# Hand-synchronised five-engine pipeline for masked multi-head attention and a sign-weight FFN over 16 batches, in raw Bass

A Trainium2 kernel in raw Bass, reviewed for correctness before it was run.

## The reference

~~~python
import numpy as np
import jax
import jax.numpy as jnp
def _softmax(x, axis=-1):
    return jax.nn.softmax(x, axis=axis)
def _gelu(x):
    return jax.nn.gelu(x, approximate=True)
def _silu(x):
    return jax.nn.silu(x)
def _sigmoid(x):
    return jax.nn.sigmoid(x)
def _layernorm(x, axis=-1, eps=1e-05):
    m = jnp.mean(x, axis=axis, keepdims=True)
    v = jnp.var(x, axis=axis, keepdims=True)
    return (x - m) / jnp.sqrt(v + eps)
def _scatter_add(tgt, idx, src, axis=0):
    return tgt.at[idx].add(src)
def _segment_sum(src, seg, n):
    return jax.ops.segment_sum(src, seg, n)
kernel_name = 'mk_adaln_ffn_d1_seqx_r8_7691d2'
def setup_inputs(seed: int=0):
    np.random.seed(seed)
    _w = jnp.asarray
    def _rec_inputs():
        import jax
        import jax.numpy as jnp
        _rk = jax.random.key(seed)
        x = 7.22e-05 + 1 * jax.random.normal(jax.random.fold_in(_rk, 1), (16, 128, 256), jnp.float32)
        _lenS = 128 - jax.random.randint(jax.random.fold_in(_rk, 7), (16,), 0, max(1, 128 // 4) + 1, jnp.int32)
        _lenS2 = 128 - jax.random.randint(jax.random.fold_in(_rk, 8), (16,), 0, max(1, 128 // 4) + 1, jnp.int32)
        cond_2048 = jax.random.bernoulli(jax.random.fold_in(_rk, 11), 0.5063, (16, 256)).astype(jnp.float32)
        return (x, cond_2048)
    x, cond_2048 = _rec_inputs()
    def _L0_cond_setup():
        import jax, jax.numpy as jnp
        import numpy as np
        NH = 8
        NEG = -1e+30
        key = jax.random.key(seed)
        k1, k2, k3, k4 = jax.random.split(key, 4)
        B, D, T = (4, 128, 256)
        x = jax.random.normal(k1, (B, D, T), dtype=jnp.float32)
        mask = jax.random.randint(k2, (B, T), 0, 2).astype(jnp.float32)
        lim = float(np.sqrt(6.0 / (D + D)))
        Wq = jax.random.uniform(k3, (D, D), dtype=jnp.float32, minval=-lim, maxval=lim)
        Wo = jax.random.uniform(k4, (D, D), dtype=jnp.float32, minval=-lim, maxval=lim)
        return {'x': x, 'mask': mask, 'Wq': Wq, 'Wo': Wo}
    _L0_cond_all = _L0_cond_setup()
    _L0_cond_in = {k: v for k, v in _L0_cond_all.items() if k in ('Wq', 'Wo')}
    del _L0_cond_all
    def _L0_ffn_setup():
        import jax, jax.numpy as jnp
        import numpy as np
        @jax.custom_vjp
        def ste_sign(x):
            return jnp.sign(x)
        def _ste_fwd(x):
            return (jnp.sign(x), None)
        def _ste_bwd(_, g):
            return (g,)
        ste_sign.defvjp(_ste_fwd, _ste_bwd)
        D_MODEL = 256
        D_HIDDEN = 1024
        key = jax.random.key(seed)
        k_x, k_up, k_dn = jax.random.split(key, 3)
        x = jax.random.normal(k_x, (2, 256, D_MODEL), dtype=jnp.float32)
        up_weight = jax.random.normal(k_up, (D_HIDDEN, D_MODEL), dtype=jnp.float32) * 0.02
        down_weight = jax.random.normal(k_dn, (D_MODEL, D_HIDDEN), dtype=jnp.float32) * 0.02
        up_scale = jnp.ones((D_HIDDEN,), dtype=jnp.float32)
        down_scale = jnp.ones((D_MODEL,), dtype=jnp.float32)
        output_scale = jnp.ones((1,), dtype=jnp.float32)
        return {'x': x, 'up_weight': up_weight, 'down_weight': down_weight, 'up_scale': up_scale, 'down_scale': down_scale, 'output_scale': output_scale}
    _L0_ffn_all = _L0_ffn_setup()
    _L0_ffn_in = {k: v for k, v in _L0_ffn_all.items() if k in ('up_weight', 'down_weight', 'up_scale', 'down_scale', 'output_scale')}
    del _L0_ffn_all
    return {'x': x, 'cond_2048': cond_2048, 'L0_cond_Wq': _L0_cond_in['Wq'], 'L0_cond_Wo': _L0_cond_in['Wo'], 'L0_ffn_up_weight': _L0_ffn_in['up_weight'], 'L0_ffn_down_weight': _L0_ffn_in['down_weight'], 'L0_ffn_up_scale': _L0_ffn_in['up_scale'], 'L0_ffn_down_scale': _L0_ffn_in['down_scale'], 'L0_ffn_output_scale': _L0_ffn_in['output_scale']}
def reference(x, cond_2048, L0_cond_Wq, L0_cond_Wo, L0_ffn_up_weight, L0_ffn_down_weight, L0_ffn_up_scale, L0_ffn_down_scale, L0_ffn_output_scale):
    import jax
    import jax.numpy as jnp
    def _L0_cond_ref(x, mask, Wq, Wo):
        import jax, jax.numpy as jnp
        import numpy as np
        NH = 8
        NEG = -1e+30
        B, D, T = x.shape
        dk = D // NH
        scale = 1.0 / jnp.sqrt(jnp.asarray(dk, x.dtype))
        xt = jnp.transpose(x, (0, 2, 1))
        q = xt @ Wq.T
        qh = q.reshape(B, T, NH, dk).transpose(0, 2, 1, 3)
        scores = scale * jnp.einsum('bhqd,bhkd->bhqk', qh, qh)
        cmask = mask[:, None, None, :]
        rmask = mask[:, None, :, None]
        logits = (scores * cmask + (1.0 - cmask) * NEG) * rmask
        attn = jax.nn.softmax(logits, axis=-1)
        ctx = jnp.einsum('bhqk,bhkd->bhqd', attn, qh)
        ctx = ctx.transpose(0, 2, 1, 3).reshape(B, T, D)
        out = ctx @ Wo.T
        return jnp.transpose(out, (0, 2, 1))
    def _L0_ffn_ref(x, up_weight, down_weight, up_scale, down_scale, output_scale):
        import jax, jax.numpy as jnp
        import numpy as np
        @jax.custom_vjp
        def ste_sign(x):
            return jnp.sign(x)
        def _ste_fwd(x):
            return (jnp.sign(x), None)
        def _ste_bwd(_, g):
            return (g,)
        ste_sign.defvjp(_ste_fwd, _ste_bwd)
        D_MODEL = 256
        D_HIDDEN = 1024
        up_w = ste_sign(up_weight)
        down_w = ste_sign(down_weight)
        hidden = jnp.einsum('bsd,hd->bsh', x, up_w) * up_scale
        hidden = jax.nn.relu(hidden)
        out = jnp.einsum('bsh,dh->bsd', hidden, down_w) * down_scale
        return out * output_scale
    x = x + _L0_ffn_ref(_L0_cond_ref(x, cond_2048, L0_cond_Wq, L0_cond_Wo), L0_ffn_up_weight, L0_ffn_down_weight, L0_ffn_up_scale, L0_ffn_down_scale, L0_ffn_output_scale)
    return x
_drawn_inputs = setup_inputs
def setup_inputs(seed=0):
    import zlib
    import numpy as np
    out = dict(_drawn_inputs(seed))
    spreads = {'L0_ffn_up_scale': (1.0, 0.2), 'L0_ffn_down_scale': (1.0, 0.2)}
    factors = {}
    for name, (base, spread) in spreads.items():
        noise = np.random.default_rng([zlib.crc32(name.encode()), seed]).standard_normal(out[name].shape)
        drawn = base * np.exp(spread * noise) if base else spread * noise
        out[name] = jnp.asarray(drawn.astype(out[name].dtype))
    for name, factor in factors.items():
        out[name] = (out[name] * factor).astype(out[name].dtype)
    return out
~~~

## The kernel

A first version; none has passed the check yet.

The kernel streams sixteen batches through a software pipeline. While batch b is exponentiated and attended, row maxima are taken for batch b+1, and batch b+2 is projected, split into three bf16 parts and re-stacked through DRAM. Scores are one bf16 matmul over 97 or 99 stacked rows, which carry the hi/mid/lo products, the mask term and the negated row maximum. The FFN runs one pair of batches behind, in float32r with a hi/lo split. All ordering is by explicit semaphores, with a rolled loop of four slots per trip.

~~~python
from contextlib import ExitStack
import concourse.bass as bass
from concourse import mybir
F32 = mybir.dt.float32
F32R = mybir.dt.float32r
BF16 = mybir.dt.bfloat16
ACT = mybir.ActivationFunctionType
ALU = mybir.AluOpType
AX_X = mybir.AxisListType.X
B, D, T = 16, 128, 256
NH = 8
DK = D // NH
HID = 1024
P = 128
TT = T // P
HT = HID // P
HALF = NH // 2
SCALE = DK ** -0.5
NEG = -1e30 / SCALE
BLOCKS = 2 * T // 32
RING = 4
ROW_MID, ROW_HI, ROW_R, ROW_LO, ROW_NEG = 0, DK, 2 * DK, 2 * DK + 1, 3 * DK + 1
ROWS = 3 * DK + 2
K_MASKED = 6 * DK + 1
K_ALL = K_MASKED + 2
class Slot:
    def __init__(self, turn, j):
        self.turn, self.j = turn, j
        self.b = turn * RING + (2 + j)
        self.odd = j % 2 == 1
        self.pair = turn * 2 + j // 2
        self.pair_buf = (j // 2) % 2
    def batch(self, d):
        n = 2 + self.j + d
        return self.turn * RING + n, n % RING, self.turn + n // RING
def attention_ffn(nc, x, mask, wq_by_head, wq_by_dim, wo_t, up_t, down_t, up_scale, down_scale,
                  output_scale, out):
    parts = nc.dram_tensor("parts_dram", (B, ROWS, NH * T), BF16, kind="Internal").ap()
    ctx = ExitStack()
    with ctx:
        def sb(name, shape, dt=F32):
            return ctx.enter_context(nc.sbuf_tensor(name, shape, dt))
        def pb(name):
            return ctx.enter_context(nc.psum_tensor(name, [P, 512], F32))
        def sem(name):
            return ctx.enter_context(nc.semaphore(name))
        x_all = sb("x_all", [P, B, T])
        mask_all = sb("mask_all", [P, B, T])
        out_all = sb("out_all", [P, B, T])
        wq_h = sb("wq_h", [P, D])
        wq_d = sb("wq_d", [P, D])
        wo_pad = sb("wo_pad", [P, 2, D])
        up_raw = sb("up_raw", [P, TT, HID])
        down_raw = sb("down_raw", [P, HT, T])
        up_sign = sb("up_sign", [P, TT, HID], F32R)
        down_sign = sb("down_sign", [P, HT, T], F32R)
        up_sc = sb("up_sc", [P, HT])
        down_sc = sb("down_sc", [P, T])
        out_sc = sb("out_sc", [P, 1])
        out_scale = sb("out_scale", [P, T])
        ident = sb("ident", [P, P], BF16)
        mask16 = sb("mask16", [B, T])
        r16 = sb("r16", [B, T], BF16)
        neg16 = sb("neg16", [B, T], BF16)
        x_masked = [sb(f"x_masked{i}", [P, T]) for i in range(2)]
        x_copy = [sb(f"x_copy{i}", [P, T]) for i in range(2)]
        q_parts = [sb(f"q_parts{i}", [P, 3, T], BF16) for i in range(2)]
        q_rest = sb("q_rest", [P, T])
        key_stack = [sb(f"key_stack{i}", [P, NH, T], BF16) for i in range(RING)]
        query_stack = [sb(f"query_stack{i}", [P, NH, T], BF16) for i in range(RING)]
        v_ones = [sb(f"v_ones{i}", [P, TT, NH, 32]) for i in range(2)]
        maxima = sb("maxima", [P, 2, HALF, TT])
        neg_max = sb("neg_max", [P, 2, 2, HALF * TT], BF16)
        neg_max_rows = [sb(f"neg_max_rows{i}", [2 * HALF * TT, P], BF16) for i in range(2)]
        probs = sb("probs", [P, NH, TT * T])
        turned_context = sb("turned_context", [P, 2 * T])
        inverse_sums = sb("inverse_sums", [P, BLOCKS])
        normal_context = sb("normal_context", [P, 2 * T])
        context = sb("context", [P, 2, T])
        o_hi = [sb(f"o_hi{i}", [P, TT, 2, D], F32R) for i in range(2)]
        o_lo = [sb(f"o_lo{i}", [P, TT, 2, D], F32R) for i in range(2)]
        hidden = sb("hidden", [P, HT, 2 * D])
        hid_hi = sb("hid_hi", [P, HT, 2 * D], F32R)
        hid_lo = sb("hid_lo", [P, HT, 2 * D], F32R)
        ps_exp = [pb(f"ps_exp{i}") for i in range(2)]
        ps_max = [pb(f"ps_max{i}") for i in range(2)]
        ps_ctx = pb("ps_ctx")
        ps_proj = pb("ps_proj")
        ps_up = pb("ps_up")
        ps_down = pb("ps_down")
        ps_neg_max = ps_proj[0:2 * HALF * TT, 0:P // 2].bitcast(BF16)
        weights_loaded, wo_loaded = sem("weights_loaded"), sem("wo_loaded")
        x_first, x_rest = sem("x_first"), sem("x_rest")
        mask_loaded, mask_stored = sem("mask_loaded"), sem("mask_stored")
        ffn_loaded, scales_loaded = sem("ffn_loaded"), sem("scales_loaded")
        parts_stored = sem("parts_stored")
        stack_loaded = [sem(f"stack_loaded{i}") for i in range(RING)]
        max_loaded = [sem(f"max_loaded{i}") for i in range(2)]
        out_stored = sem("out_stored")
        zeroed, constants_set = sem("zeroed"), sem("constants_set")
        ident_zeroed, ident_made = sem("ident_zeroed"), sem("ident_made")
        x_masked_ready, x_prepared = sem("x_masked_ready"), sem("x_prepared")
        hid_lo_done, out_ready = sem("hid_lo_done"), sem("out_ready")
        projected, max_scored, exp_scored = sem("projected"), sem("max_scored"), sem("exp_scored")
        max_turned, attended, out_projected = sem("max_turned"), sem("attended"), sem("out_projected")
        up_done, down_done = sem("up_done"), sem("down_done")
        signs_made = sem("signs_made")
        q_hi_done, v_done, max_copied = sem("q_hi_done"), sem("v_done"), sem("max_copied")
        exp_done, o_hi_done, relu_done = sem("exp_done"), sem("o_hi_done"), sem("relu_done")
        mask_rows_made = sem("mask_rows_made")
        scale_made = sem("scale_made")
        q_rest_done, q_mid_done, q_lo_done = sem("q_rest_done"), sem("q_mid_done"), sem("q_lo_done")
        maxed, max_hi_done, max_split = sem("maxed"), sem("max_hi_done"), sem("max_split")
        context_turned, inverted, normalised = sem("context_turned"), sem("inverted"), sem("normalised")
        context_done, o_lo_done = sem("context_done"), sem("o_lo_done")
        hid_hi_done, scaled = sem("hid_hi_done"), sem("scaled")
        block = ctx.enter_context(nc.Block())
        def pipeline(engine, first, slot, last):
            first()
            for j in (-2, -1):
                slot(Slot(0, j), attends_before=j == -1, ffn=False, ahead1=True, ahead2=True)
            with engine.Fori(0, (B - RING) // RING) as turn:
                for j in range(RING):
                    slot(Slot(turn, j), attends_before=True, ffn=True, ahead1=True, ahead2=True)
            for j in (0, 1):
                slot(Slot((B - RING) // RING, j), attends_before=True, ffn=True, ahead1=j == 0, ahead2=False)
            last()
        @block.sync
        def _(sp):
            def load_parts(b, r):
                def rows(at, n, twice=False):
                    src = parts[b, at:at + n, :]
                    if twice:
                        src = bass.AP(src.tensor, src.offset, [[0, 2], [NH * T, n], [1, NH * T]])
                    return src
                key, query, done = key_stack[r], query_stack[r], stack_loaded[r]
                sp.dma_start(key[0:2 * DK, :, :], rows(ROW_MID, DK, True)).then_inc(done, 16)
                sp.dma_start(query[0:4 * DK, :, :], rows(ROW_MID, 2 * DK, True)).then_inc(done, 16)
                sp.dma_start(key[2 * DK:4 * DK, :, :], rows(ROW_HI, DK, True)).then_inc(done, 16)
                sp.dma_start(key[4 * DK:5 * DK, :, :], rows(ROW_HI, DK)).then_inc(done, 16)
                sp.dma_start(query[4 * DK:5 * DK, :, :], rows(ROW_LO, DK)).then_inc(done, 16)
                sp.dma_start(key[5 * DK:K_MASKED, :, :], rows(ROW_LO, DK + 1)).then_inc(done, 16)
                sp.dma_start(query[5 * DK:K_MASKED, :, :], rows(ROW_HI, DK + 1)).then_inc(done, 16)
            def store_parts(b, i):
                dst = parts[b, 0:2 * DK, :].rearrange("(s d) (h t) -> (d h) s t", s=2, h=NH)
                sp.wait_ge(q_hi_done, b + 1)
                sp.wait_ge(q_mid_done, b + 1)
                sp.dma_start(dst, q_parts[i][:, 0:2, :]).then_inc(parts_stored, 16)
                dst = parts[b, ROW_LO:ROW_LO + DK, :].rearrange("d (h t) -> (d h) t", h=NH)
                sp.wait_ge(q_lo_done, b + 1)
                sp.dma_start(dst, q_parts[i][:, 2, :]).then_inc(parts_stored, 16)
            def load_maxima(b, r, half):
                sp.wait_ge(max_copied, b * 2 + (half + 1))
                sp.dma_start(query_stack[r][K_MASKED:K_ALL, half * HALF:(half + 1) * HALF, :],
                             neg_max_rows[half][:, :]).then_inc(max_loaded[half], 16)
            def first():
                sp.dma_start(x_all[:, 0:2, :], x[0:2].rearrange("b p t -> p b t")).then_inc(x_first, 16)
                sp.dma_start(mask_all[:, 0:2, :], mask[0:2, :].partition_broadcast(P)).then_inc(x_first, 16)
                sp.dma_start(mask16[:, :], mask).then_inc(mask_loaded, 16)
                sp.dma_start(wq_h[:, :], wq_by_head).then_inc(weights_loaded, 16)
                sp.dma_start(wq_d[:, :], wq_by_dim).then_inc(weights_loaded, 16)
                sp.wait_ge(mask_rows_made, 1)
                for row, rows in ((ROW_R, r16), (ROW_NEG, neg16)):
                    for h in range(NH):
                        sp.dma_start(parts[:, row, h * T:(h + 1) * T], rows[:, :]).then_inc(mask_stored, 16)
                sp.wait_ge(mask_stored, 2 * NH * 16)
                for b in range(2):
                    store_parts(b, b)
                    sp.wait_ge(parts_stored, 32 * (b + 1))
                    if b == 0:
                        sp.wait_ge(constants_set, 1)
                    load_parts(b, b)
                sp.dma_start(x_all[:, 2:B, :], x[2:B].rearrange("b p t -> p b t")).then_inc(x_rest, 16)
                sp.dma_start(mask_all[:, 2:B, :], mask[2:B, :].partition_broadcast(P)).then_inc(x_rest, 16)
                load_maxima(0, 0, 0)
                sp.wait_ge(zeroed, 1)
                for j in range(HALF):
                    sp.dma_start(wo_pad[32 * j:32 * j + DK, :, :],
                                 wo_t.rearrange("(g j d) o -> j d g o", g=2, j=HALF)[j]).then_inc(wo_loaded, 16)
                sp.dma_start(up_raw[:, :, :], up_t.rearrange("(k p) n -> p k n", p=P)).then_inc(ffn_loaded, 16)
                sp.dma_start(down_raw[:, :, :], down_t.rearrange("(k p) n -> p k n", p=P)).then_inc(ffn_loaded, 16)
                sp.dma_start(up_sc[:, :], up_scale).then_inc(scales_loaded, 16)
                sp.dma_start(down_sc[:, :], down_scale.partition_broadcast(P)).then_inc(scales_loaded, 16)
                sp.dma_start(out_sc[:, :], output_scale.partition_broadcast(P)).then_inc(scales_loaded, 16)
            def store_out(pair):
                sp.wait_ge(out_ready, pair + 1)
                sp.dma_start(out[bass.ds(pair * 2, 2)].rearrange("b p t -> p b t"),
                             out_all[:, bass.ds(pair * 2, 2), :]).then_inc(out_stored, 16)
            def slot(s, attends_before, ffn, ahead1, ahead2):
                b, r, _ = s.batch(0)
                load_maxima(b, r, 1)
                if ahead2:
                    b2, r2, _ = s.batch(2)
                    store_parts(b2, r2 % 2)
                if ahead1:
                    b1, r1, _ = s.batch(1)
                    load_maxima(b1, r1, 0)
                if ahead2:
                    sp.wait_ge(parts_stored, b2 * 32 + 32)
                    if attends_before and not isinstance(b, int) or (isinstance(b, int) and b >= 2):
                        sp.wait_ge(exp_scored, (b - 1) * NH)
                    load_parts(b2, r2)
                if ffn and s.odd:
                    store_out(s.pair)
            def last():
                store_out(B // 2 - 1)
                sp.wait_ge(out_stored, 16 * (B // 2))
            pipeline(sp, first, slot, last)
        @block.gpsimd
        def _(pool):
            def prepare(b, i):
                nc.gpsimd.tensor_tensor(x_masked[i][:, :], x_all[:, b, :], mask_all[:, b, :],
                                        ALU.mult).then_inc(x_masked_ready, 1)
                nc.gpsimd.tensor_copy(x_copy[i][:, :], x_all[:, b, :]).then_inc(x_prepared, 1)
            def first():
                pool.wait_ge(x_first, 32)
                for b in range(2):
                    prepare(b, b)
                nc.gpsimd.memset(ident[:, :], 0.0).then_inc(ident_zeroed, 1)
                pool.wait_ge(ident_zeroed, 1)
                nc.gpsimd.affine_select(out=ident[:, :], in_=ident[:, :], compare_op=ALU.not_equal, fill=1.0,
                                        base=0, pattern=[[-1, P]], channel_multiplier=1).then_inc(ident_made, 1)
                nc.gpsimd.memset(wo_pad[:, :, :], 0.0).then_inc(zeroed, 1)
                pool.wait_ge(x_rest, 32)
            def hid_low(pair, t):
                pool.wait_ge(hid_hi_done, pair * HT + (t + 1))
                nc.gpsimd.tensor_tensor(hid_lo[:, t, :], hidden[:, t, :], hid_hi[:, t, :],
                                        ALU.subtract).then_inc(hid_lo_done, 1)
            def residual(pair):
                pool.wait_ge(scaled, pair + 1)
                o = out_all[:, bass.ds(pair * 2, 2), :]
                nc.gpsimd.tensor_tensor(o, o, x_all[:, bass.ds(pair * 2, 2), :], ALU.add).then_inc(out_ready, 1)
            def slot(s, attends_before, ffn, ahead1, ahead2):
                if ahead2:
                    b2, r2, _ = s.batch(2)
                    pool.wait_ge(projected, b2 - 1)
                    prepare(b2, r2 % 2)
                if ffn:
                    for t in range(HALF):
                        hid_low(s.pair, t + (HALF if s.odd else 0))
                    if s.odd:
                        residual(s.pair)
            def last():
                for t in range(HT):
                    hid_low(B // 2 - 1, t)
                residual(B // 2 - 1)
            pipeline(pool, first, slot, last)
        @block.tensor
        def _(pe):
            def project(b, i, after_maxima):
                pe.wait_ge(x_masked_ready, b + 1)
                if after_maxima is not None:
                    pe.wait_ge(max_copied, after_maxima)
                nc.tensor.matmul(ps_proj[:, 0:T], wq_d[:, :], x_masked[i][:, :], start=True, stop=True)
                pe.wait_ge(x_prepared, b + 1)
                for t in range(TT):
                    mm = nc.tensor.matmul(ps_proj[:, T + t * D:T + (t + 1) * D], x_copy[i][:, t * P:(t + 1) * P],
                                          wq_h[:, :], start=True, stop=True)
                mm.then_inc(projected, 1)
            def score_max(b, r, uses, h):
                if h == 0:
                    pe.wait_ge(stack_loaded[r], uses * 112 + 112)
                if not (isinstance(b, int) and b == 0 and h < 2):
                    pe.wait_ge(maxed, b * NH + (h - 1))
                for t in range(TT):
                    mm = nc.tensor.matmul(ps_max[h % 2][:, t * T:(t + 1) * T],
                                          query_stack[r][0:K_MASKED, h, t * P:(t + 1) * P],
                                          key_stack[r][0:K_MASKED, h, :], start=True, stop=True)
                mm.then_inc(max_scored, 1)
            def score_exp(b, r, h):
                if h % HALF == 0:
                    pe.wait_ge(max_loaded[h // HALF], b * 16 + 16)
                if not (isinstance(b, int) and b == 0 and h < 2):
                    pe.wait_ge(exp_done, b * NH + (h - 1))
                for t in range(TT):
                    mm = nc.tensor.matmul(ps_exp[h % 2][:, t * T:(t + 1) * T],
                                          key_stack[r][0:K_ALL, h, t * P:(t + 1) * P],
                                          query_stack[r][0:K_ALL, h, :], start=True, stop=True)
                mm.then_inc(exp_scored, 1)
            def turn_maxima(b, half):
                pe.wait_ge(max_split, b * 2 + (half + 1))
                if half == 1:
                    pe.wait_ge(max_copied, b * 2 + 1)
                nc.tensor.transpose(ps_neg_max, neg_max[:, half, :, :].rearrange("p s c -> p (s c)"),
                                    ident[:, :]).then_inc(max_turned, 1)
            def attend(b, i, half):
                pe.wait_ge(exp_done, b * NH + (half + 1) * HALF)
                if half == 0:
                    pe.wait_ge(v_done, b + 1)
                for t in range(TT):
                    for j in range(HALF):
                        h = half * HALF + j
                        mm = nc.tensor.matmul(ps_ctx[32 * j:32 * j + 32, half * T:(half + 1) * T],
                                              v_ones[i][:, t, h, :], probs[:, h, t * T:(t + 1) * T],
                                              start=t == 0, stop=t == TT - 1)
                mm.then_inc(attended, 1)
            def project_out(b):
                pe.wait_ge(context_done, b + 1)
                for t in range(TT):
                    for g in range(2):
                        mm = nc.tensor.matmul(ps_ctx[:, t * D:(t + 1) * D], context[:, g, t * P:(t + 1) * P],
                                              wo_pad[:, g, :], start=g == 0, stop=g == 1)
                mm.then_inc(out_projected, 1)
            def up(pair, i, t):
                if t == 0:
                    pe.wait_ge(o_lo_done, pair * 2 + 2)
                else:
                    pe.wait_ge(relu_done, pair * HT + t)
                for n, (k, part) in enumerate((k, part) for k in range(TT) for part in (o_hi, o_lo)):
                    mm = nc.tensor.matmul(ps_up[:, 0:2 * D], up_sign[:, k, t * P:(t + 1) * P],
                                          part[i][:, k, :, :].rearrange("p b s -> p (b s)"),
                                          start=n == 0, stop=n == 2 * TT - 1)
                mm.then_inc(up_done, 1)
            def down(pair, bi, t):
                if bi == 0:
                    pe.wait_ge(hid_lo_done, pair * HT + (t + 1))
                for part in (hid_hi, hid_lo):
                    mm = nc.tensor.matmul(ps_down[:, bi * T:(bi + 1) * T], part[:, t, bi * D:(bi + 1) * D],
                                          down_sign[:, t, :], start=t == 0 and part is hid_hi,
                                          stop=t == HT - 1 and part is hid_lo)
                if bi == 1 and t == HT - 1:
                    mm.then_inc(down_done, 1)
            def first():
                pe.wait_ge(weights_loaded, 32)
                project(0, 0, None)
                pe.wait_ge(q_rest_done, 1)
                project(1, 1, None)
                pe.wait_ge(ident_made, 1)
                for h in range(NH):
                    score_max(0, 0, 0, h)
                    if h == 5:
                        pe.wait_ge(q_rest_done, 2)
                        turn_maxima(0, 0)
                pe.wait_ge(wo_loaded, 16 * HALF)
                pe.wait_ge(signs_made, 2)
            def slot(s, attends_before, ffn, ahead1, ahead2):
                b, r, uses = s.batch(0)
                for h in range(NH):
                    if h == 0:
                        turn_maxima(b, 1)
                    score_exp(b, r, h)
                    if ahead1:
                        b1, r1, uses1 = s.batch(1)
                        score_max(b1, r1, uses1, h)
                    if h == 0 and attends_before:
                        attend(b - 1, (r - 1) % 2, 1)
                    if h == 1 and ahead2:
                        b2, r2, _ = s.batch(2)
                        project(b2, r2 % 2, b * 2 + 2)
                    if h == 2 and attends_before:
                        project_out(b - 1)
                    if h == 5:
                        if attends_before:
                            pe.wait_ge(o_lo_done, b)
                        attend(b, r % 2, 0)
                    if h == 6 and ahead1:
                        if ahead2:
                            pe.wait_ge(q_rest_done, b2 + 1)
                        turn_maxima(b1, 0)
                    if ffn and not s.odd and h >= 4:
                        up(s.pair, s.pair_buf, h - 4)
                    if ffn and s.odd and h < 4:
                        up(s.pair, s.pair_buf, h + 4)
                    if ffn and s.odd and h >= 4:
                        for t in range(4):
                            down(s.pair, (h - 4) // 2, (h % 2) * 4 + t)
            def last():
                attend(B - 1, (B - 1) % 2, 1)
                project_out(B - 1)
                for t in range(HT):
                    up(B // 2 - 1, 1, t)
                for bi in range(2):
                    for t in range(HT):
                        down(B // 2 - 1, bi, t)
            pipeline(pe, first, slot, last)
        @block.scalar
        def _(act):
            def split_projection(b, i):
                act.wait_ge(projected, b + 1)
                if not (isinstance(b, int) and b < 2):
                    act.wait_ge(parts_stored, (b - 1) * 32)
                nc.scalar.copy(q_parts[i][:, 1, :], ps_proj[:, 0:T]).then_inc(q_hi_done, 1)
                nc.scalar.copy(v_ones[i][:, :, :, 0:DK],
                               ps_proj[:, T:2 * T].rearrange("p (t h d) -> p t h d", t=TT, h=NH)).then_inc(v_done, 1)
            def copy_maxima(b, half):
                act.wait_ge(max_turned, b * 2 + (half + 1))
                nc.scalar.copy(neg_max_rows[half][:, :], ps_neg_max).then_inc(max_copied, 1)
            def exps(b, h):
                act.wait_ge(exp_scored, b * NH + (h + 1))
                if h % HALF == 0 and not (isinstance(b, int) and b == 0):
                    act.wait_ge(attended, b * 2 + (h // HALF - 1))
                nc.scalar.activation(probs[:, h, :], ps_exp[h % 2][:, :], ACT.Exp, scale=SCALE).then_inc(exp_done, 1)
            def o_high(b, pair_buf, bi):
                act.wait_ge(out_projected, b + 1)
                nc.scalar.copy(o_hi[pair_buf][:, :, bi, :],
                               ps_ctx[:, 0:T].rearrange("p (t d) -> p t d", t=TT)).then_inc(o_hi_done, 1)
            def relu(pair, t):
                act.wait_ge(up_done, pair * HT + (t + 1))
                nc.scalar.activation(hidden[:, t, :], ps_up[:, 0:2 * D], ACT.Relu,
                                     scale=up_sc[:, t:t + 1]).then_inc(relu_done, 1)
            def slot(s, attends_before, ffn, ahead1, ahead2):
                b, r, _ = s.batch(0)
                for h in range(NH):
                    if h == 0:
                        copy_maxima(b, 1)
                    exps(b, h)
                    if h == 2 and ahead2:
                        b2, r2, _ = s.batch(2)
                        split_projection(b2, r2 % 2)
                    if h == 3 and attends_before:
                        o_high(b - 1, ((r - 1) % RING) // 2, (r - 1) % 2)
                    if h == 6 and ahead1:
                        copy_maxima(s.batch(1)[0], 0)
                    if ffn and not s.odd and h >= 4:
                        relu(s.pair, h - 4)
                    if ffn and s.odd and h < 4:
                        relu(s.pair, h + 4)
            def last():
                o_high(B - 1, 1, 1)
                for t in range(HT):
                    relu(B // 2 - 1, t)
            def first():
                for b in range(2):
                    split_projection(b, b)
                copy_maxima(0, 0)
                act.wait_ge(ffn_loaded, 32)
                nc.scalar.sign(up_sign[:, :, :], up_raw[:, :, :]).then_inc(signs_made, 1)
                nc.scalar.sign(down_sign[:, :, :], down_raw[:, :, :]).then_inc(signs_made, 1)
                act.wait_ge(scales_loaded, 48)
            pipeline(act, first, slot, last)
        @block.vector
        def _(dve):
            def split_projection(b, i):
                dve.wait_ge(v_done, b + 1)
                dve.wait_ge(q_hi_done, b + 1)
                nc.vector.tensor_tensor(q_rest[:, :], ps_proj[:, 0:T], q_parts[i][:, 1, :],
                                        ALU.subtract).then_inc(q_rest_done, 1)
                dve.wait_ge(q_rest_done, b + 1)
                nc.vector.tensor_copy(q_parts[i][:, 0, :], q_rest[:, :]).then_inc(q_mid_done, 1)
                dve.wait_ge(q_mid_done, b + 1)
                nc.vector.tensor_tensor(q_parts[i][:, 2, :], q_rest[:, :], q_parts[i][:, 0, :],
                                        ALU.subtract).then_inc(q_lo_done, 1)
            def maximum(b, h):
                dve.wait_ge(max_scored, b * NH + (h + 1))
                nc.vector.reduce_max(maxima[:, h // HALF, h % HALF, :],
                                     ps_max[h % 2][:, :].rearrange("p (t k) -> p t k", t=TT),
                                     AX_X).then_inc(maxed, 1)
            def split_maxima(b, half):
                m = maxima[:, half, :, :].rearrange("p h t -> p (h t)")
                dve.wait_ge(maxed, b * NH + (half + 1) * HALF)
                nc.vector.tensor_scalar(neg_max[:, half, 0, :], m, -1.0, None, ALU.mult).then_inc(max_hi_done, 1)
                dve.wait_ge(max_hi_done, b * 2 + (half + 1))
                nc.vector.scalar_tensor_tensor(out=neg_max[:, half, 1, :], in0=m, scalar=-1.0,
                                               in1=neg_max[:, half, 0, :], op0=ALU.mult,
                                               op1=ALU.subtract).then_inc(max_split, 1)
            def normalise(b):
                turned = turned_context[:, :].rearrange("p (n c) -> p n c", c=32)
                dve.wait_ge(attended, b * 2 + 2)
                nc.vector.transpose(turned_context[:, :], ps_ctx[:, :]).then_inc(context_turned, 1)
                dve.wait_ge(context_turned, b + 1)
                nc.vector.reciprocal(inverse_sums[:, :], turned[:, :, DK]).then_inc(inverted, 1)
                dve.wait_ge(inverted, b + 1)
                nc.vector.tensor_tensor(normal_context[:, :].rearrange("p (n c) -> p n c", c=32)[:, :, 0:DK],
                                        turned[:, :, 0:DK],
                                        inverse_sums[:, :].rearrange("p (n a) -> p n a", a=1).broadcast_to(
                                            [P, BLOCKS, DK]), ALU.mult).then_inc(normalised, 1)
                dve.wait_ge(normalised, b + 1)
                nc.vector.transpose(context[:, :, :].rearrange("p g t -> p (g t)"),
                                    normal_context[:, :]).then_inc(context_done, 1)
            def o_low(b, pair_buf, bi):
                dve.wait_ge(o_hi_done, b + 1)
                nc.vector.tensor_tensor(o_lo[pair_buf][:, :, bi, :],
                                        ps_ctx[:, 0:T].rearrange("p (t d) -> p t d", t=TT),
                                        o_hi[pair_buf][:, :, bi, :], ALU.subtract).then_inc(o_lo_done, 1)
            def hid_high(pair, t):
                dve.wait_ge(relu_done, pair * HT + (t + 1))
                nc.vector.tensor_copy(hid_hi[:, t, :], hidden[:, t, :]).then_inc(hid_hi_done, 1)
            def scale_out(pair):
                dve.wait_ge(down_done, pair + 1)
                nc.vector.tensor_tensor(out_all[:, bass.ds(pair * 2, 2), :],
                                        ps_down[:, :].rearrange("p (b t) -> p b t", b=2),
                                        out_scale[:, :].rearrange("p (a t) -> p a t", a=1).broadcast_to([P, 2, T]),
                                        ALU.mult).then_inc(scaled, 1)
            def first():
                dve.wait_ge(mask_loaded, 16)
                nc.vector.tensor_copy(r16[:, :], mask16[:, :])
                nc.vector.tensor_scalar(neg16[:, :], mask16[:, :], -NEG, NEG, ALU.mult,
                                        ALU.add).then_inc(mask_rows_made, 1)
                for r in range(RING):
                    one = nc.vector.memset(key_stack[r][6 * DK:K_ALL, :, :], 1.0)
                for i in range(2):
                    one = nc.vector.memset(v_ones[i][:, :, :, DK:2 * DK], 1.0)
                nc.vector.memset(normal_context[:, :], 0.0)
                one.then_inc(constants_set, 1)
                for b in range(2):
                    split_projection(b, b)
                for h in range(NH):
                    maximum(0, h)
                    if h == HALF - 1:
                        split_maxima(0, 0)
                split_maxima(0, 1)
                dve.wait_ge(scales_loaded, 48)
                nc.vector.tensor_scalar(out_scale[:, :], down_sc[:, :], out_sc[:, 0:1], None,
                                        ALU.mult).then_inc(scale_made, 1)
                dve.wait_ge(scale_made, 1)
            def slot(s, attends_before, ffn, ahead1, ahead2):
                b, r, _ = s.batch(0)
                for h in range(NH):
                    if ahead1:
                        b1 = s.batch(1)[0]
                        maximum(b1, h)
                        if h == HALF - 1:
                            split_maxima(b1, 0)
                        if h == NH - 1:
                            split_maxima(b1, 1)
                    if h == 1 and attends_before:
                        normalise(b - 1)
                    if h == 2 and ahead2:
                        b2, r2, _ = s.batch(2)
                        split_projection(b2, r2 % 2)
                    if h == 3 and attends_before:
                        o_low(b - 1, ((r - 1) % RING) // 2, (r - 1) % 2)
                    if ffn and not s.odd and h >= 4:
                        hid_high(s.pair, h - 4)
                    if ffn and s.odd and h < 4:
                        hid_high(s.pair, h + 4)
                if ffn and s.odd:
                    scale_out(s.pair)
            def last():
                normalise(B - 1)
                o_low(B - 1, 1, 1)
                for t in range(HT):
                    hid_high(B // 2 - 1, t)
                scale_out(B // 2 - 1)
            pipeline(dve, first, slot, last)
def kernel(x, cond_2048, L0_cond_Wq, L0_cond_Wo, L0_ffn_up_weight, L0_ffn_down_weight, L0_ffn_up_scale,
           L0_ffn_down_scale, L0_ffn_output_scale):
    import numpy as np
    import concourse.bacc as bacc
    from concourse import mybir as mb
    from concourse.bass_utils import run_bass_kernel_spmd
    nc = bacc.Bacc("TRN2", target_bir_lowering=False, num_devices=1)
    wq_t = np.asarray(L0_cond_Wq).T
    laid = {
        "x": np.asarray(x),
        "mask": np.asarray(cond_2048),
        "wq_by_head": wq_t,
        "wq_by_dim": wq_t.reshape(D, NH, DK).transpose(0, 2, 1).reshape(D, D),
        "wo_t": np.asarray(L0_cond_Wo).T,
        "up_t": np.asarray(L0_ffn_up_weight).T,
        "down_t": np.asarray(L0_ffn_down_weight).T,
        "up_scale": np.asarray(L0_ffn_up_scale).reshape(HT, P).T,
        "down_scale": np.asarray(L0_ffn_down_scale),
        "output_scale": np.asarray(L0_ffn_output_scale),
    }
    laid = {f"in_{k}": np.ascontiguousarray(v) for k, v in laid.items()}
    args = [nc.dram_tensor(k, v.shape, mb.dt.from_np(v.dtype), kind="ExternalInput").ap() for k, v in laid.items()]
    out = nc.dram_tensor("out", (B, D, T), F32, kind="ExternalOutput").ap()
    attention_ffn(nc, *args, out)
    r = run_bass_kernel_spmd(nc, [laid], core_ids=[0])
    return r.results[0]["out"]
~~~

## The check

The check is the build for the chip, then a run in the instruction-level simulator with its race detector on. The run must end, and the outputs must be finite and agree with the reference within bounds. The ways it can end:

A. it passes
B. a data race: two accesses to the same memory (SBUF, PSUM or DRAM) that nothing orders, a PSUM bank conflict among them
C. a semaphore race: a wait that different increments can meet, or an increment or clear that is not ordered with a wait and can change what the wait sees
D. deadlock or hang: instructions wait on each other for ever, whether the build finds the cycle, the simulator stops, or the run times out
E. NaN or inf turns up in an output or on the way
F. wrong values: finite, but they differ from the reference by more than the check allows
G. a read of memory that was never written or still holds another tile's data, or an access out of bounds
H. the build refuses the kernel: no space, an operand or instruction that the hardware rules do not allow, or a check of the builder such as low-precision accumulation
I. the chip stops the program with an error

## The review, before the run

**Trips and counts.** `Slot` gives b = 0, 1, then 2..13 in three trips, then 14 and 15. `uses` for r=2 is 0, 1, 2, 3. Each stack load is seven DMAs, matching `uses * 112 + 112`. `parts_stored` gains 32 per batch, and SP waits for that before the next batch's stores. The final `out_stored` wait is 128 = 8 × 16. No wait can be met by a mixture of increments.

**PSUM banks (all eight used).**
- `ps_proj`: DVE waits for `v_done` and `q_hi_done`, so ACT and DVE never share the bank. `project(b2, ..., b * 2 + 2)` follows the copy of the maxima. In slot 14 there is no projection, but `score_exp` at h=4 waits for `max_loaded[1]`, which orders `turn_maxima(15, 0)`.
- `ps_ctx`: `attended`, `context_done`, `o_hi_done` and `o_lo_done` form a chain. Concurrent accumulation groups sit in different quadrants.
- `ps_max`, `ps_exp`: the waits of `b * NH + (h - 1)` free the bank used two heads earlier.
- `ps_up`, `ps_down`: safe through `relu_done`, ACT program order, and `hid_lo_done` after DVE's `scale_out`.

**SBUF reuse.**
- `probs`: the waits for `attended` at 2b−1 and 2b are right.
- `neg_max_rows`: PE has waited for the previous load before the next transpose.
- Key and query ring of four: `exp_scored >= (b-1)*NH` covers batch b−2, the previous user.
- `x_masked` and `x_copy` die at the projection; `q_parts` die at their stores. Two copies suffice.
- `hidden`, `hid_hi`, `hid_lo`, `o_hi`, `o_lo`: ordered through PE program order.

**`v_ones`, the least trusted place.** It has two copies (`for i in range(2)`), but V lives much longer than the other projection results. In slot b, ACT runs `split_projection(b2, r2 % 2)` at h == 2, with b2 = b+2. Since r2 = (r+2) % 4, the index r2 % 2 equals r % 2. That call copies batch b+2's V into `v_ones[r % 2]`.

In the same slot PE runs `attend(b, r % 2, 0)` at h == 5, and `attend(b, ..., 1)` comes at h == 0 of the next slot. Both read that copy as batch b's V. Three batches' V must be live at once: b, b+1 and b+2.

With numbers, in slot 0 `project(2, 0, 2)` runs at h=1. ACT does `exps(0,2)`, then overwrites `v_ones[0]` with batch 2's V, then does `exps(0,3)`. PE's `attend(0, 0, 0)` waits for `exp_done >= 4`, which only `exps(0,3)` satisfies. The read therefore always follows the overwrite. `v_done >= b + 1` is already met and protects nothing, because it is only a lower bound.

The accesses are ordered, so the race detector has nothing to report. The overwrite is also ordered after the previous reader, `attend(b-2, ..., 1)`, through `projected`. Batches 0..13 combine their own probabilities with the V of batch b+2; only 14 and 15 are right. All data is finite. The FFN sums 256 and then 1024 signed terms, so its output is large beside x and the error cannot hide.

**Layouts and numerics.** The stacked products are mid·mid, mid·hi, hi·mid, hi·hi, hi·lo and lo·hi. R times NEG lands on row 96. Masked queries give all-zero logits and uniform weights, as in the reference. The blockwise DVE transpose, the ones columns and `wo_pad` agree. Unused rows are zeroed on both sides.

**Deadlock.** SP's `load_maxima(b1, r1, 0)` needs PE at h=6 of the same slot. PE needs from SP only the loads of the previous slot and `load_maxima(b, r, 1)`, issued earlier. No cycle was found.

**Build.** SBUF is about 185 KiB per partition, under the roughly 208 KiB usable figure of the Trainium skill's "SBUF — State Buffer". Remaining doubt: DMAs whose two sides have equal counts but different shapes, such as `[2,4,256]` from `[16,128]`, and float32r operands on several engines.

A 2%, B 6%, C 2%, D 3%, E 2%, F 75%, G 2%, H 7%, I 1%.

Forecast: F.

## The result

The version failed with a data race.

~~~text
RaceCondition: Single-core race (core 0)
WRITE(q_rest) without proper synchronization with prior op READ(q_rest) which is DVE instruction #12, but this WRITE is only synchronized with DVE instructions through #11.
Prior Instruction I-2332 : DVE TensorTensor wait:S[q_mid_done]>=1 out=[dt.bfloat16@q_parts0_set+512:[[768, 128], [1, 256]]] in=[dt.float32@q_rest_set:[[256, 128], [1, 256]], dt.bfloat16@q_parts0_set:[[768, 128], [1, 256]]] op=AluOpType.subtract  update:S[q_lo_done]++1
Current Instruction I-2335 : DVE TensorTensor wait:S[q_hi_done]>=2 out=[dt.float32@q_rest_set:[[256, 128], [1, 256]]] in=[dt.float32@ps_proj_set:[[512, 128], [1, 256]], dt.bfloat16@q_parts1_set+256:[[768, 128], [1, 256]]] op=AluOpType.subtract  update:S[q_rest_done]++1
~~~

## The repair

A later version passed the same check. Against the failing version:

~~~diff
--- before.py
+++ after.py
@@ -68,7 +68,7 @@
         q_rest = sb("q_rest", [P, T])
         key_stack = [sb(f"key_stack{i}", [P, NH, T], BF16) for i in range(RING)]
         query_stack = [sb(f"query_stack{i}", [P, NH, T], BF16) for i in range(RING)]
-        v_ones = [sb(f"v_ones{i}", [P, TT, NH, 32]) for i in range(2)]
+        v_ones = [sb(f"v_ones{i}", [P, TT, NH, 32]) for i in range(RING)]
         maxima = sb("maxima", [P, 2, HALF, TT])
         neg_max = sb("neg_max", [P, 2, 2, HALF * TT], BF16)
         neg_max_rows = [sb(f"neg_max_rows{i}", [2 * HALF * TT, P], BF16) for i in range(2)]
@@ -197,8 +197,6 @@
                     load_maxima(b1, r1, 0)
                 if ahead2:
                     sp.wait_ge(parts_stored, b2 * 32 + 32)
-                    if attends_before and not isinstance(b, int) or (isinstance(b, int) and b >= 2):
-                        sp.wait_ge(exp_scored, (b - 1) * NH)
                     load_parts(b2, r2)
                 if ffn and s.odd:
                     store_out(s.pair)
@@ -283,7 +281,7 @@
                     pe.wait_ge(max_copied, b * 2 + 1)
                 nc.tensor.transpose(ps_neg_max, neg_max[:, half, :, :].rearrange("p s c -> p (s c)"),
                                     ident[:, :]).then_inc(max_turned, 1)
-            def attend(b, i, half):
+            def attend(b, r, half):
                 pe.wait_ge(exp_done, b * NH + (half + 1) * HALF)
                 if half == 0:
                     pe.wait_ge(v_done, b + 1)
@@ -291,7 +289,7 @@
                     for j in range(HALF):
                         h = half * HALF + j
                         mm = nc.tensor.matmul(ps_ctx[32 * j:32 * j + 32, half * T:(half + 1) * T],
-                                              v_ones[i][:, t, h, :], probs[:, h, t * T:(t + 1) * T],
+                                              v_ones[r][:, t, h, :], probs[:, h, t * T:(t + 1) * T],
                                               start=t == 0, stop=t == TT - 1)
                 mm.then_inc(attended, 1)
             def project_out(b):
@@ -343,7 +341,7 @@
                         b1, r1, uses1 = s.batch(1)
                         score_max(b1, r1, uses1, h)
                     if h == 0 and attends_before:
-                        attend(b - 1, (r - 1) % 2, 1)
+                        attend(b - 1, (r - 1) % RING, 1)
                     if h == 1 and ahead2:
                         b2, r2, _ = s.batch(2)
                         project(b2, r2 % 2, b * 2 + 2)
@@ -352,7 +350,7 @@
                     if h == 5:
                         if attends_before:
                             pe.wait_ge(o_lo_done, b)
-                        attend(b, r % 2, 0)
+                        attend(b, r, 0)
                     if h == 6 and ahead1:
                         if ahead2:
                             pe.wait_ge(q_rest_done, b2 + 1)
@@ -365,7 +363,7 @@
                         for t in range(4):
                             down(s.pair, (h - 4) // 2, (h % 2) * 4 + t)
             def last():
-                attend(B - 1, (B - 1) % 2, 1)
+                attend(B - 1, (B - 1) % RING, 1)
                 project_out(B - 1)
                 for t in range(HT):
                     up(B // 2 - 1, 1, t)
@@ -375,12 +373,12 @@
             pipeline(pe, first, slot, last)
         @block.scalar
         def _(act):
-            def split_projection(b, i):
+            def split_projection(b, i, r):
                 act.wait_ge(projected, b + 1)
                 if not (isinstance(b, int) and b < 2):
                     act.wait_ge(parts_stored, (b - 1) * 32)
                 nc.scalar.copy(q_parts[i][:, 1, :], ps_proj[:, 0:T]).then_inc(q_hi_done, 1)
-                nc.scalar.copy(v_ones[i][:, :, :, 0:DK],
+                nc.scalar.copy(v_ones[r][:, :, :, 0:DK],
                                ps_proj[:, T:2 * T].rearrange("p (t h d) -> p t h d", t=TT, h=NH)).then_inc(v_done, 1)
             def copy_maxima(b, half):
                 act.wait_ge(max_turned, b * 2 + (half + 1))
@@ -406,7 +404,7 @@
                     exps(b, h)
                     if h == 2 and ahead2:
                         b2, r2, _ = s.batch(2)
-                        split_projection(b2, r2 % 2)
+                        split_projection(b2, r2 % 2, r2)
                     if h == 3 and attends_before:
                         o_high(b - 1, ((r - 1) % RING) // 2, (r - 1) % 2)
                     if h == 6 and ahead1:
@@ -421,7 +419,7 @@
                     relu(B // 2 - 1, t)
             def first():
                 for b in range(2):
-                    split_projection(b, b)
+                    split_projection(b, b, b)
                 copy_maxima(0, 0)
                 act.wait_ge(ffn_loaded, 32)
                 nc.scalar.sign(up_sign[:, :, :], up_raw[:, :, :]).then_inc(signs_made, 1)
@@ -431,6 +429,8 @@
         @block.vector
         def _(dve):
             def split_projection(b, i):
+                if not (isinstance(b, int) and b == 0):
+                    dve.wait_ge(q_lo_done, b)
                 dve.wait_ge(v_done, b + 1)
                 dve.wait_ge(q_hi_done, b + 1)
                 nc.vector.tensor_tensor(q_rest[:, :], ps_proj[:, 0:T], q_parts[i][:, 1, :],
@@ -460,6 +460,8 @@
                 dve.wait_ge(context_turned, b + 1)
                 nc.vector.reciprocal(inverse_sums[:, :], turned[:, :, DK]).then_inc(inverted, 1)
                 dve.wait_ge(inverted, b + 1)
+                if not (isinstance(b, int) and b == 0):
+                    dve.wait_ge(context_done, b)
                 nc.vector.tensor_tensor(normal_context[:, :].rearrange("p (n c) -> p n c", c=32)[:, :, 0:DK],
                                         turned[:, :, 0:DK],
                                         inverse_sums[:, :].rearrange("p (n a) -> p n a", a=1).broadcast_to(
@@ -488,7 +490,7 @@
                                         ALU.add).then_inc(mask_rows_made, 1)
                 for r in range(RING):
                     one = nc.vector.memset(key_stack[r][6 * DK:K_ALL, :, :], 1.0)
-                for i in range(2):
+                for i in range(RING):
                     one = nc.vector.memset(v_ones[i][:, :, :, DK:2 * DK], 1.0)
                 nc.vector.memset(normal_context[:, :], 0.0)
                 one.then_inc(constants_set, 1)
~~~

## Which parts matter

Each of these was run through the same check:

- the repair without its part at lines 286 to 294 (from `def attend(b, i, half):`) of the failing version: passed the check
- only the part of the repair at lines 346 to 368 (from `attend(b - 1, (r - 1) % 2, 1)`) of the failing version: was refused by the build ("IndexError: list index out of range /   line 375, in _: pipeline(pe, first, slot, last) /   line 124, in pipeline: slot(Slot(turn, j), attends_before=True, ffn=True, ahead1=True, ahead2=True)")
- only the part of the repair at lines 434 to 491 (from `dve.wait_ge(v_done, b + 1)`) of the failing version: was refused by the build ("IndexError: list index out of range /   line 431, in attention_ffn: @block.vector /   line 539, in _: pipeline(dve, first, slot, last)")
- the repair without its part at lines 71 to 201 (from `v_ones = [sb(f"v_ones{i}", [P, TT, NH, 32]) for i in range(2)]`) of the failing version: was refused by the build ("IndexError: list index out of range /   line 375, in _: pipeline(pe, first, slot, last) /   line 124, in pipeline: slot(Slot(turn, j), attends_before=True, ffn=True, ahead1=True, ahead2=True)")
- the repair without its part at lines 346 to 368 (from `attend(b - 1, (r - 1) % 2, 1)`) of the failing version: gave wrong values ("output 0 (16, 128, 256): relative error 7.152e-01 (under 2e-2 is asked for); farthest at (3, 94, 228): -313.2288513183594 for 749.9029541015625")
- only the part of the repair at lines 71 to 201 (from `v_ones = [sb(f"v_ones{i}", [P, TT, NH, 32]) for i in range(2)]`) of the failing version: failed with a data race, as before

## Why

**The lines.** `q_rest` has one copy for all batches: `q_rest = sb("q_rest", [P, T])`. DVE's `split_projection(b, i)` runs three instructions on it. The first writes `q_rest` and signals `q_rest_done`. The second reads it and signals `q_mid_done`. The third reads it again for `q_parts[i][:, 2, :]` and signals `q_lo_done`.

DVE waits for the first two signals but never for `q_lo_done`. Only SP waits for that one, in `store_parts`.

**The count.** DVE's instructions in `first()` are:
- `r16` is 1 and `neg16` is 2.
- The four `key_stack` memsets are 3 to 6, and the two `v_ones` memsets are 7 and 8.
- The `normal_context` memset is 9.
- For batch 0, the rest is 10, the mid copy is 11, and the low subtraction is 12.

Number 12 is the message's prior operation: it waits for `q_mid_done` >= 1 and increments `q_lo_done`. The current instruction waits for `q_hi_done` >= 2, so it is batch 1's first subtraction, which overwrites `q_rest`.

DVE's own wait on `q_mid_done` covers instructions through 11, as the message says. The route through other engines reaches no further: ACT's second `q_hi_done` follows `project(1, 1, None)`, before which PE waits for `q_rest_done` >= 1, and that is instruction 10. Nothing covers 12. The checker does not take program order on DVE as an order between one compute instruction's read and a later one's write.

By the code, only this trip is exposed. Before every later `split_projection`, DVE passes a `maxed` wait, in `split_maxima`, that is met only by a `reduce_max` issued after the previous batch's low subtraction.

**What removes it.** The added line is `dve.wait_ge(q_lo_done, b)`, skipped for b = 0. For batch 1 it asks for one increment, which is instruction 12's. The overwrite then follows the completed read, so this is a real order and a cure.

No run isolates this line. Its part alone (lines 434 to 491) was refused by the build, because the same part memsets `v_ones` over `RING` while only two copies exist. The part at lines 71 to 201 alone still failed with the race.

**What has nothing to do with the race.**
- The growth of `v_ones` to four copies, together with the ring index in ACT's writes and PE's reads, cures a second, separate fault: with two copies, ACT writes batch b+2's V over batch b's before PE attends batch b.
- The run without lines 346 to 368 shows the effect. There the ring has four copies but PE still reads index r % 2, and the check gave wrong values, farthest in batch 3. By the code, batch 3 then reads copy 1, which already holds batch 5's V.
- The failing version makes the same b+2 mix-up for batches 0 to 13. The race stopped it first. The failing version with only the race cured is not run.
- The part at lines 286 to 294 only renames a parameter. Without it the repair passed.
- The removed `exp_scored` wait was redundant. SP reaches `load_parts(b2, r2)` after `q_hi_done` for b2, hence after PE's `project(b2, ...)`, which follows every `score_exp` of batch b−2 in PE's order. The passing version lacks the wait.
- The added `dve.wait_ge(context_done, b)` guards the same pattern on `normal_context`. There `o_low` already waits for `o_hi_done`, which depends on `context_done` through PE and ACT. Whether the check needs the added wait is not run.

## On a chip

Nothing shown settles whether the chip would go wrong. The Trainium skill's "VectorE: DVE Perf Modes" measures that a same-engine read after a write without a semaphore can be stale, but it gives no measurement of a write after a read, and VectorE's queue is strict FIFO. The code also makes the overwrite wait for PE and ACT work on batch 1, which delays it but does not order it after the read.

## The review in hindsight

The review missed the race. Its list under "SBUF reuse" names `probs`, `x_masked`, `q_parts`, the rings and others, but leaves out the single-copy scratch tiles that DVE alone both reads and writes: `q_rest`, `normal_context`, `turned_context`, `inverse_sums` and `maxima`. The step "DVE waits for `v_done` and `q_hi_done`" looked at the first subtraction only as a reader of `ps_proj`, not as a writer of `q_rest`. No order was worked out for same-engine reuse.

The code gave a sign. DVE waits on its own `q_rest_done` and `q_mid_done`, so program order was not being relied on for a read after a write. Looking up who waits for `q_lo_done` finds only SP. The first reuse, batch 1 in `first()`, then has no cover.

The sentence "The accesses are ordered, so the race detector has nothing to report" was sound for `v_ones`, but it says nothing about the other tiles, and the forecast left a data race at 6%.

The `v_ones` analysis itself appears right. The repair changes that among other things, and a run with the old read indices gave wrong values. It was a second fault behind the one that stopped the run, so the letter was wrong though the finding was real.

## What to carry to other kernels

For each scratch tile with one copy, find the last reader on each engine in a trip and ask which wait, on that reader's signal or on one that follows it, stands before the next trip's first write, even when both run on one engine. Check the unrolled prologue on its own: waits that cover the reuse in the loop may be absent there. A data race can stop the check before a value error shows, so one finding does not close the search; and a buffer needs at least as many copies as there are batches alive in the same part of it at once.
